# A change to a kernel

A Trainium2 kernel in raw Bass. Each change is traced through the code before it is run; then its result is given, and at the end why.

## The inputs

The reference program's inputs, by name, type and shape:

~~~text
L0_attn_x: float32 [2, 1024, 128]
L0_attn_q_w: float32 [128, 128]
L0_attn_q_b: float32 [128]
L0_attn_k_w: float32 [128, 128]
L0_attn_k_b: float32 [128]
L0_attn_v_w: float32 [128, 128]
L0_attn_v_b: float32 [128]
L0_attn_out_w: float32 [128, 128]
L0_attn_out_b: float32 [128]
L0_attn_proj: float32 [32, 8]
L0_attn_gamma: float32 [128]
L0_attn_beta: float32 [128]
L0_ffn_norm_w: float32 [128]
L0_ffn_wq: float32 [128, 2048]
L0_ffn_keys: float32 [8, 32, 2, 128]
L0_ffn_expert_down: float32 [1024, 128]
L0_ffn_expert_up: float32 [1024, 128]
L1_attn_Wq: float32 [128, 128]
L1_attn_Wk: float32 [128, 128]
L1_attn_Wv: float32 [128, 128]
L1_attn_Wo: float32 [128, 128]
L1_ffn_gate_w: float32 [15, 128]
L1_ffn_fc1_w: float32 [15, 256, 128]
L1_ffn_fc1_b: float32 [15, 256]
L1_ffn_geglu_mult: float32 [15, 128]
L1_ffn_fc2_w: float32 [15, 128, 128]
L1_ffn_fc2_b: float32 [15, 128]
L1_ffn_s_fc1_w: float32 [512, 128]
L1_ffn_s_fc1_b: float32 [512]
L1_ffn_s_geglu_mult: float32 [256]
L1_ffn_s_fc2_w: float32 [128, 256]
L1_ffn_s_fc2_b: float32 [128]
L2_attn_Wq: float32 [2, 128, 128]
L2_attn_Wk: float32 [128, 128]
L2_attn_Wv: float32 [128, 128]
L2_attn_Wo: float32 [128, 256]
L2_ffn_router_weight: float32 [32, 128]
L2_ffn_e_score_bias: float32 [32]
L2_ffn_gate_up_proj: float32 [32, 128, 128]
L2_ffn_down_proj: float32 [32, 128, 64]
L2_ffn_shared_gate_w: float32 [128, 128]
L2_ffn_shared_up_w: float32 [128, 128]
L2_ffn_shared_down_w: float32 [128, 128]
L3_attn_Wq: float32 [128, 1024]
L3_attn_Wk: float32 [128, 1024]
L3_attn_Wv: float32 [128, 1024]
L3_attn_Wg: float32 [128, 1024]
L3_attn_Wa: float32 [128, 16]
L3_attn_ba: float32 [16]
L3_attn_Wo: float32 [1024, 128]
L3_attn_gn_w: float32 [1024]
L3_attn_gn_b: float32 [1024]
L3_ffn_w_gate: float32 [352, 128]
L3_ffn_w_up: float32 [352, 128]
L3_ffn_w_down: float32 [128, 352]
~~~

## The kernel

This version passes the check below. Parts that the changes do not touch are left out, as marked.

~~~python
from contextlib import ExitStack
from itertools import zip_longest
import numpy as np
import concourse.bass as bass
from concourse import mybir
FP32 = mybir.dt.float32
FP32R = mybir.dt.float32r
BF16 = mybir.dt.bfloat16
I32 = mybir.dt.int32
ALU = mybir.AluOpType
ACT = mybir.ActivationFunctionType
AX = mybir.AxisListType
P = 128
B = 2
T = 1024
NT = B * T // P
CT = T // P
GT = 4
NG = NT // GT
# ... lines 20 to 49 left out
COUNTERS = """
# ... lines 51 to 55 left out
    xn_ready_act xn_ready xn_transposed
# ... lines 57 to 61 left out
        self.sem = sem
        self.base = 1
    def at(self, n):
        return self.base + n
    def passed(self, n):
        self.base += n
class Core:
    def __init__(self, nc, ctx):
# ... lines 70 to 79 left out
        self.xn = self.keep("x_norm", [P, NT, P])
# ... lines 81 to 84 left out
        self.ident = self.keep("ident", [P, P])
# ... lines 86 to 93 left out
        return self.ctx.enter_context(self.nc.sbuf_tensor(name, shape, dt))
    def scratch(self, ctx, name, shape, dt=FP32):
        self.names += 1
        return ctx.enter_context(self.nc.sbuf_tensor(f"{name}_{self.names}", shape, dt))
    def counter(self, name):
# ... lines 99 to 105 stand in the diff
    with nc.Block() as block:
        @block.sync
        def _(sp):
            sp.dma_start(k.x[:], x_dram.rearrange("b (c p) d -> p (b c) d", p=P)).then_inc(x_in.sem, 16)
            if load is not None:
                load(sp)
            sp.wait_ge(x_in.sem, x_in.at(16))
        @block.scalar
        def _(act):
            for i, c in enumerate(k.counters[names[0]] for names in k.signals):
                if i % 2 and c is not x_in:
                    act.sem_inc(c.sem, 1)
        @block.vector
        def _(dve):
            for i, c in enumerate(k.counters[names[0]] for names in k.signals):
                if i % 2 == 0 and c is not x_in:
                    dve.sem_inc(c.sem, 1)
        @block.gpsimd
        def _(pool):
            nc.gpsimd.memset(k.ones[:], 1.0)
            nc.gpsimd.drain()
            nc.gpsimd.affine_select(k.ident[:], k.ones[:], pattern=[[1, P]], base=0, channel_multiplier=-1,
# ... lines 128 to 133 stand in the diff
    for t in tiles:
        nc.vector.bn_stats(k.stats[:, t, :], k.x[:, t, :])
    nc.vector.drain()
    for t in tiles:
        nc.vector.bn_aggr(k.mv[:, t, :], k.stats[:, t, :])
    nc.vector.drain()
class Norm:
    ACT_TILE = GT - 1
    def __init__(self, k, ctx, rms_eps=None):
# ... lines 143 to 146 left out
        self.roots = 1 if rms_eps is None else 2
        self.var_ready, self.std_ready, self.affine = [k.counter("norm_" + n) for n in ("var_ready", "std_ready", "affine")]
        self.xn_ready_act, self.xn_ready = k.counter("xn_ready_act"), k.counter("xn_ready")
        self.transposed, self.copied = k.counter("xn_transposed"), k.counter("xnT_copied")
    def moments(self, dve):
# ... lines 152 to 159 left out
        if self.rms_eps is not None:
# ... lines 161 to 170 left out
        nc.vector.scalar_tensor_tensor(shift[:], mv[:, :, 0], -1.0, rstd[:], op0=ALU.mult,
                                       op1=ALU.mult).then_inc(self.affine.sem, 1)
    def vector(self, dve):
        k, nc, mv, rstd = self.k, self.k.nc, self.k.mv, self.rstd
        self.moments(dve)
        for t in range(NT):
            if t % GT == self.ACT_TILE:
                continue
            nc.vector.tensor_scalar(k.xn[:, t, :], k.x[:, t, :], mv[:, t, 0:1], rstd[:, t:t + 1],
                                    ALU.subtract, ALU.mult).then_inc(self.xn_ready.sem, 1)
    def tensor(self, pe, groups=range(NG)):
        k, nc = self.k, self.k.nc
        for g in groups:
            for j in range(GT):
# ... lines 185 to 187 left out
                else:
                    pe.wait_ge(self.xn_ready.sem, self.xn_ready.at(g * (GT - 1) + j + 1))
                ins = nc.tensor.transpose(k.bank[g][:, j * P:(j + 1) * P], k.xn[:, t, :], k.ident[:])
            ins.then_inc(self.transposed.sem, 1)
    def roots_of(self, act):
# ... lines 193 to 196 left out
        act.wait_ge(self.affine.sem, self.affine.at(1))
    def scales(self, act):
        k, nc = self.k, self.k.nc
        self.roots_of(act)
        for t in range(self.ACT_TILE, NT, GT):
            nc.scalar.activation(k.xn[:, t, :], k.x[:, t, :], ACT.Identity, bias=self.shift[:, t:t + 1],
                                 scale=self.rstd[:, t:t + 1]).then_inc(self.xn_ready_act.sem, 1)
    def copy_turned(self, act, g):
        k = self.k
        act.wait_ge(self.transposed.sem, self.transposed.at(g + 1))
        k.nc.scalar.copy(k.xnT[:, g * 512:(g + 1) * 512], k.bank[g][:]).then_inc(self.copied.sem, 1)
    def passed(self, turn=True, act=NG, dve=NT - NG):
        self.var_ready.passed(self.roots)
        self.std_ready.passed(self.roots)
        self.affine.passed(1)
        self.xn_ready.passed(dve)
        self.xn_ready_act.passed(act)
        self.transposed.passed(NG * turn)
        self.copied.passed(NG * turn)
def norm(k, rms_eps=None, load=None, turn=True):
    nc = k.nc
    with ExitStack() as ctx:
        n = Norm(k, ctx, rms_eps)
        block = ctx.enter_context(nc.Block())
        @block.sync
        def _(sp):
            if load is not None:
                load(sp)
        @block.vector
        def _(dve):
            n.vector(dve)
        @block.tensor
        def _(pe):
            if turn:
                n.tensor(pe)
        @block.scalar
        def _(act):
            n.scales(act)
            for g in range(NG if turn else 0):
                n.copy_turned(act, g)
    n.passed(turn)
PK_H, PK_K, PK_TOP = 8, 32, 16
PK_E = PK_K * PK_K
# ... lines 240 to 243 left out
_at = 2 * PK_K
# ... lines 245 to 250 left out
class ProductKeys:
    def __init__(self, k, ctx, x_dram, wqT, keysT, downT, up, norm_w):
        nc = k.nc
        self.simw = k.scratch(ctx, "pk_simw", [P, 2 * PK_H * PK_K])
        self.down = k.scratch(ctx, "pk_down", [P, PK_E])
        self.up = k.scratch(ctx, "pk_up", [P, PK_E // P, P])
        self.pick = k.scratch(ctx, "pk_pick", [P, PK_K, PK_K], FP32R)
        loaded, folded, scaled = k.counter("loaded"), k.counter("pk_folded"), k.counter("pk_scaled")
        self.normed = n_ = Norm(k, ctx, RMS_EPS)
        with ExitStack() as inner:
            wq = k.scratch(inner, "pk_wq", [P, 2 * PK_H, P])
            keys = k.scratch(inner, "pk_keys", [P, 2 * PK_H, PK_K])
            nw = k.scratch(inner, "pk_norm_w", [P, 1])
            def load(sp):
                sp.dma_start(wq[:], wqT.rearrange("(h c) d -> c h d", c=P)).then_inc(loaded.sem, 16)
                sp.dma_start(keys[:], keysT).then_inc(loaded.sem, 16)
# ... lines 267 to 284 stand in the diff
                for h in range(2 * PK_H):
                    ins = nc.tensor.matmul(k.bank[0][:, h * PK_K:(h + 1) * PK_K], wq[:, h, :], keys[:, h, :],
                                           start=True, stop=True)
                ins.then_inc(folded.sem, 1)
            @block.vector
            def _(dve):
                n_.vector(dve)
                dve.wait_ge(loaded.sem, loaded.at(80))
                nc.vector.tensor_scalar(self.down[:], self.down[:], nw[:, 0:1], None, ALU.mult)
                dve.wait_ge(folded.sem, folded.at(1))
                nc.vector.tensor_scalar(self.simw[:], k.bank[0][:], nw[:, 0:1], None,
                                        ALU.mult).then_inc(scaled.sem, 1)
# ... lines 297 to 299 left out
def product_key_ffn(k, pk, load=None):
# ... lines 301 to 312 left out
    with ExitStack() as ctx:
        scaled_before = pk.normed is not None
        n_ = pk.normed if scaled_before else Norm(k, ctx, RMS_EPS)
        pk.normed = None
        sims2 = k.scratch(ctx, "pk_sims", [P, 2, PK_H, 2, PK_K])
        parts2 = k.scratch(ctx, "pk_sim_parts", [P, 2, PK_H, 2, 2 * PK_K], FP32R)
        both = k.scratch(ctx, "pk_sim_both", [P, 2, PK_H, P], FP32R)
        best2 = k.scratch(ctx, "pk_best", [P, 2, PK_H, 2, PK_BEST])
        not_best2 = k.scratch(ctx, "pk_not_best", [P, 2, PK_H, PK_K])
# ... lines 322 to 331 left out
        block = ctx.enter_context(nc.Block())
        @block.sync
        def _(sp):
            if load is not None:
                load(sp)
        sums_ps, comb_ps, low_ps, high_ps = k.banks[:, 0:4, :], k.bank[4:6], k.bank[6], k.bank[7]
        half_of = lambda e: slice(e * HALF, (e + 1) * HALF)
        heads_of = lambda e: slice(e * HEADS, (e + 1) * HEADS)
        @block.gpsimd
        def _(pool):
            def split_low(i):
                pool.wait_ge(sim_high.sem, sim_high.at(i + 1))
                nc.gpsimd.tensor_tensor(parts2[:, i % 2, :, 1, :], sims2[:, i % 2].rearrange("p h a k -> p h (a k)"),
                                        parts2[:, i % 2, :, 0, :].bitcast(FP32), ALU.subtract).then_inc(sim_low.sem, 1)
            def add_rects(i):
                best, cand = best2[:, i % 2], cand2[:, i % 2]
                for i0, i1, j0, j1, at in PK_RECTS:
                    m, n = i1 - i0, j1 - j0
                    ins = nc.gpsimd.tensor_tensor(
                        cand[:, :, at:at + m * n].rearrange("p h (i j) -> p h i j", i=m),
                        best[:, :, 0, i0:i1].unsqueeze(3).to_broadcast([P, PK_H, m, n]),
                        best[:, :, 1, j0:j1].unsqueeze(2).to_broadcast([P, PK_H, m, n]), ALU.add)
                return ins
            def add_candidates(i):
                sims, best, cand = sims2[:, i % 2], best2[:, i % 2], cand2[:, i % 2]
                pool.wait_ge(best_ready.sem, best_ready.at(i + 1))
                nc.gpsimd.tensor_tensor(not_best2[:, i % 2], sims[:, :, 1, :], best[:, :, 1, 0:1].to_broadcast([P, PK_H, PK_K]),
                                        ALU.subtract).then_inc(below.sem, 1)
# ... lines 360 to 407 left out
        def _(pe):
            def project(i):
                if i <= 1:
                    pe.wait_ge(n_.copied.sem, n_.copied.at(NG if i else 1))
# ... lines 412 to 418 left out
            def turn(i, e):
                to = (low_ps, high_ps)[e]
# ... lines 421 to 733 left out
        self.func, self.biased = func, biased
# ... lines 735 to 743 left out
class ExpertInputs:
# ... lines 745 to 755 left out
    def load(self, sp):
# ... lines 757 to 759 left out
        if self.key_bias is not None:
            sp.dma_start(self.key_bias[:], key_bias_dram.to_broadcast([P, m.experts])).then_inc(self.loaded.sem, 16)
# ... lines 762 to 781 left out
def experts_ffn(k, ew, load_next=None):
# ... lines 783 to 793 left out
    (var_ready, std_ready, affine, xn_ready_act, xn_ready, transposed, copied, logits, shifted, exped, comb_ready, comb_t,
# ... lines 795 to 804 left out
    group_of = lambda g: slice(g * 512, (g + 1) * 512)
# ... lines 806 to 809 left out
    with ExitStack() as ctx:
# ... lines 811 to 822 left out
        block = ctx.enter_context(nc.Block())
# ... lines 824 to 829 left out
        over = lambda a, n: a.unsqueeze(2).to_broadcast([P, n, E])
        product_of = lambda i: hid[:, i, :] if i < AHEAD else prod_ps[i % 2]
        @block.sync
        def _(sp):
            def store_comb(g):
                sp.wait_ge(comb_out.sem, comb_out.at(g + 1))
                sp.dma_start(k.comb_dram[0:C, group_of(g)], comb_rows[0:C, g % 2, :]).then_inc(stored.sem, 16)
            def spread_comb(i):
                g, u = divmod(i, U)
                if u == 0:
                    sp.wait_ge(stored.sem, stored.at(16 * (g + 1)))
                if i >= COMB_SLOTS:
                    sp.wait_ge(weighted.sem, weighted.at(i - COMB_SLOTS + 1))
                for h in range(m.halves):
                    rows = slice(h * P // m.halves, (h + 1) * P // m.halves)
                    c = u * m.halves + h
                    sp.dma_start(comb[rows, i % COMB_SLOTS, :], k.comb_dram[c:c + 1, group_of(g)]
                                 .to_broadcast([P // m.halves, 512])).then_inc(comb_in[i % COMB_SLOTS].sem, 16)
            store_comb(0)
            for i in range(ALL):
                if i in STORE:
                    store_comb(STORE[i])
                spread_comb(i)
                if i == U // 2 and load_next is not None:
                    load_next(sp)
        @block.gpsimd
        def _(pool):
            def leave_low(u):
                pool.wait_ge(w_high.sem, w_high.at(u + 1))
                nc.gpsimd.tensor_tensor(low[:, u, :], raw[:, u, 0:3 * P], high[:, u, :].bitcast(FP32),
                                        ALU.subtract).then_inc(w_low_pool.sem, 1)
            def split_hidden(i):
# ... lines 862 to 867 stand in the diff
                for u in range(EARLY):
                    leave_low(u)
            for i in range(ALL):
                if new and EARLY + i < POOL_UNITS:
                    leave_low(EARLY + i)
                split_hidden(i)
        @block.tensor
        def _(pe):
            def turn_x(g):
                for j in range(GT):
# ... lines 878 to 880 left out
                    else:
                        pe.wait_ge(xn_ready.sem, xn_ready.at(g * (GT - 1) + j + 1))
                    ins = nc.tensor.transpose(norm_ps[g][:, j * P:(j + 1) * P], k.xn[:, t, :], k.ident[:])
                ins.then_inc(transposed.sem, 1)
            def route(g):
                if g == 0 and new:
                    pe.wait_ge(inp.loaded.sem, inp.loaded.at(16 * inp.loads))
                pe.wait_ge(copied.sem, copied.at(g + 1))
                for j in range(GT):
                    t = g * GT + j
                    to = logits_ps[0][:, j, :] if g == 0 else logits_ps[1][:, t - GT, :]
                    ins = nc.tensor.matmul(to, k.xnT[:, t * P:(t + 1) * P], gate[:], start=True, stop=True)
                if g in (0, NG - 1):
                    ins.then_inc(logits.sem, 1)
            def turn_comb(g):
# ... lines 896 to 902 left out
                for j in range(GT):
                    ins = nc.tensor.transpose(comb_t_ps[g][:, j * P:(j + 1) * P], tok[:, g * GT + j, :], k.ident[:])
                ins.then_inc(comb_t.sem, 1)
            def project(to, col, i):
# ... lines 907 to 909 left out
                nc.tensor.matmul(to, w_hi, x_high[:, tokens], start=True, stop=False)
                nc.tensor.matmul(to, w_hi, x_low[:, tokens], start=False, stop=False)
                return nc.tensor.matmul(to, w_lo, x_high[:, tokens], start=False, stop=True)
# ... lines 913 to 932 left out
            def project_down(i):
                g, u = divmod(i, U)
                to = out_ps[g % 2]
# ... lines 936 to 947 left out
                nc.tensor.matmul(to, w_hi, hid_low[:, i % HB, :], start=False, stop=(u == U - 1)).then_inc(down.sem, 1)
# ... lines 949 to 973 left out
        def _(act):
# ... lines 975 to 977 left out
            def read_x(g):
                act.wait_ge(transposed.sem, transposed.at(g + 1))
                nc.scalar.copy(k.xnT[:, group_of(g)], norm_ps[g]).then_inc(copied.sem, 1)
# ... lines 981 to 1014 left out
            act.wait_ge(affine.sem, affine.at(1))
# ... lines 1016 to 1052 left out
        def _(dve):
            def normalise(g):
                for t in range(g * GT, g * GT + ACT_TILE):
                    nc.vector.tensor_scalar(k.xn[:, t, :], k.x[:, t, :], k.mv[:, t, 0:1], rstd[:, t:t + 1],
                                            ALU.subtract, ALU.mult).then_inc(xn_ready.sem, 1)
            def leave_x_low(g):
                dve.wait_ge(x_rounded.sem, x_rounded.at(g + 1))
                nc.vector.tensor_tensor(x_low[:, group_of(g)], norm_ps[g], x_high[:, group_of(g)].bitcast(FP32),
                                        ALU.subtract).then_inc(x_low_ready.sem, 1)
            ranked = ex if key_bias is None else key
            def shift_logits(half, tiles):
# ... lines 1064 to 1067 left out
                nc.vector.tensor_tensor(lg[:, ts, :], logits_ps[half], over(st[:, ts], n),
                                        ALU.subtract).then_inc(shifted.sem, 1)
# ... lines 1070 to 1110 left out
            def leave_low(u):
                dve.wait_ge(w_high.sem, w_high.at(u + 1))
                nc.vector.tensor_tensor(low[:, u, :], raw[:, u, 0:3 * P], high[:, u, :].bitcast(FP32),
                                        ALU.subtract).then_inc(w_low_dve.sem, 1)
# ... lines 1115 to 1147 left out
            nc.vector.scalar_tensor_tensor(shift[:], k.mv[:, :, 0], -1.0, rstd[:], op0=ALU.mult,
                                           op1=ALU.mult).then_inc(affine.sem, 1)
# ... lines 1150 to 1213 left out
def favor_attention(k, a):
# ... lines 1215 to 1219 left out
    (loaded, set_up, proj, squared, maps, features, v_ps, v_out, scores, masked, sums, sums_out, k_tok, k_tok_out,
     state_ps, state_new, sums_tok, attn, attn_t, attn_t_out, out, res, val_set, var_ready, std_ready, rstd_ready, final,
     biased) = [k.counter(n) for n in names]
    H, D, M, G, V, NGR = FV_H, FV_D, FV_M, FV_G, FV_V, FV_GR
    SLOTS = 3
    with ExitStack() as ctx:
        n_ = Norm(k, ctx)
        s = lambda name, shape: k.scratch(ctx, "fv_" + name, shape)
        qkw, vw, ow = s("qkw", [P, 2, P]), s("vw", [P, P]), s("ow", [P, P])
        qkb, vb, ob = s("qkb", [P, 2]), s("vb", [P, P]), s("ob", [P, P])
        projw = s("projw", [P, 2, P])
        gamma, beta = s("gamma", [P, P]), s("beta", [P, P])
        log_scale, own = s("log_scale", [P, 1]), s("own", [P, G])
# ... lines 1233 to 1235 left out
        val, prod = s("val", [P, SLOTS, H, V]), s("prod", [P, 2, G, NGR, P])
# ... lines 1237 to 1242 left out
        rows = ((vb, "fv_vb"), (ob, "fv_ob"), (gamma, "fv_gamma"), (beta, "fv_beta"))
        n_loads, n_rows = 16 * len(loads), 16 * len(rows)
        rows_loaded = k.counter("rows_loaded")
        block = ctx.enter_context(nc.Block())
# ... lines 1247 to 1250 left out
        tokens = lambda n: slice(n * P, (n + 1) * P)
        group = lambda g: slice(g * 512, (g + 1) * 512)
        part = lambda h: slice(h * M, (h + 1) * M)
# ... lines 1254 to 1259 left out
        def _(sp):
            for to, name in loads:
                sp.dma_start(to[:], a[name]).then_inc(loaded.sem, 16)
            for to, name in rows:
                sp.dma_start(to[:], a[name].to_broadcast([P, P])).then_inc(rows_loaded.sem, 16)
        @block.gpsimd
        def _(pool):
            def spread_values(n):
                pool.wait_ge(v_out.sem, v_out.at(n // GT + 1))
                if n >= SLOTS:
# ... lines 1270 to 1275 stand in the diff
                xs = k.xn[:, tiles, :]
                pool.wait_ge(rstd_ready.sem, rstd_ready.at(i + 1))
                nc.gpsimd.tensor_tensor(xs, xs, mv[:, tiles, 0:1].to_broadcast(shape), ALU.subtract)
                nc.gpsimd.drain()
                nc.gpsimd.tensor_tensor(xs, xs, gamma[:].unsqueeze(1).to_broadcast(shape), ALU.mult)
                nc.gpsimd.drain()
                nc.gpsimd.tensor_tensor(xs, xs, rstd[:, tiles].unsqueeze(2).to_broadcast(shape), ALU.mult)
                nc.gpsimd.drain()
# ... lines 1284 to 1303 stand in the diff
                    if n == ENDS[i] + 1:
                        finish(i)
        @block.tensor
        def _(pe):
            def project(i, g):
                pe.wait_ge(n_.copied.sem, n_.copied.at(max(g, i) + 1))
                if g >= 1:
                    pe.wait_ge(squared.sem, squared.at(2 * g + i - 1))
                nc.tensor.matmul(proj_ps[i][:], qkw[:, i, :], k.xnT[:, group(g)], start=True, stop=True).then_inc(proj.sem, 1)
            def project_values(g):
                pe.wait_ge(n_.copied.sem, n_.copied.at(max(g, 2) + 1))
# ... lines 1315 to 1319 left out
            def map_features(i, g):
                n = 2 * g + i
                pe.wait_ge(squared.sem, squared.at(n + 1))
# ... lines 1323 to 1329 left out
            def turn_keys(n):
# ... lines 1331 to 1333 left out
                else:
                    pe.wait_ge(n_.copied.sem, n_.copied.at(NG))
                for g in range(NGR):
                    ins = nc.tensor.transpose(key_ps[:, tokens(g)], feats[:, 1, g, tokens(n)], k.ident[:])
# ... lines 1338 to 1354 left out
            def add_tile(n):
# ... lines 1356 to 1360 left out
                for g in range(NGR):
                    for h in range(G):
                        ins = nc.tensor.matmul(sum_ps[part(h), tokens(g)], val[:, n % SLOTS, g * G + h, :],
# ... lines 1364 to 1387 left out
            def turn_attention(n):
                pe.wait_ge(attn.sem, attn.at(n + 1))
                nc.tensor.transpose(tok_ps[:, 0:P], at_tok[:].rearrange("p h d -> p (h d)"), k.ident[:]).then_inc(attn_t.sem, 1)
# ... lines 1391 to 1466 left out
        def _(dve):
            def square(i, g):
# ... lines 1469 to 1471 left out
                nc.vector.tensor_tensor(sq[:, i, :], lin[:, i, :], lin[:, i, :], ALU.mult).then_inc(squared.sem, 1)
            def read_values(g):
# ... lines 1474 to 1476 left out
                nc.vector.tensor_tensor(values[:, g * GT:(g + 1) * GT, :], v_bank[:].rearrange("p (t d) -> p t d", t=GT),
                                        vb[:].unsqueeze(1).to_broadcast([P, GT, P]), ALU.add).then_inc(v_out.sem, 1)
            def mask(n):
# ... lines 1480 to 1482 left out
                for h in range(0, G, 2):
                    ins = nc.vector.tensor_tensor(prod[:, n % 2, h:h + 2, :, :].rearrange("p h g n -> p (h g) n"),
                                                  k.banks[:, 4 + h:6 + h, :].rearrange("p h (g n) -> p (h g) n", n=P),
                                                  k.causal[:].unsqueeze(1).to_broadcast([P, 2 * NGR, P]), ALU.mult)
                ins.then_inc(masked.sem, 1)
            def renew_state(n):
                dve.wait_ge(state_ps.sem, state_ps.at(turned(n) + 1))
                nc.vector.tensor_tensor(state[:],
                                        state_bank[:, 0:NGR * V].rearrange("p (g v) -> p g v", v=V).unsqueeze(2)
                                        .to_broadcast([P, NGR, G, V]),
                                        own[:].unsqueeze(1).unsqueeze(3).to_broadcast([P, NGR, G, V]),
                                        ALU.mult).then_inc(state_new.sem, 1)
            def divide(n):
                dve.wait_ge(sums_tok.sem, sums_tok.at(n + 1))
                both = tok_ps[:].rearrange("p (h v) -> p h v", h=H)
                nc.vector.reciprocal(rec[:], both[:, :, D])
                nc.vector.drain()
# ... lines 1500 to 1505 stand in the diff
                nc.vector.drain()
                nc.vector.bn_stats(stats[:, n, :], k.xn[:, n, :])
            def spread_of(i):
                nc.vector.drain()
# ... lines 1510 to 1523 left out
            square(1, 0)
            for g in range(NG):
                read_values(g)
                if g + 1 < NG:
# ... lines 1528 to 1534 stand in the diff
                    mask(n + 1)
                if n >= 1:
                    read_output(n - 1)
                for i in range(POOLED):
# ... lines 1539 to 1557 left out
            for t in last:
                nc.vector.scalar_tensor_tensor(k.xn[:, t, :], k.xn[:, t, :], mv[:, t, 0:1], gamma[:], op0=ALU.subtract,
                                               op1=ALU.mult)
            nc.vector.drain()
            for t in last:
                nc.vector.scalar_tensor_tensor(k.x[:, t, :], k.xn[:, t, :], rstd[:, t:t + 1], k.x[:, t, :], op0=ALU.mult,
                                               op1=ALU.add)
            nc.vector.drain()
            measure(k, last)
    k.measured = True
    n_.passed()
# ... lines 1569 to 1575 stand in the diff
    for sig in (v_ps, v_out):
        sig.passed(NG)
    for sig in (proj, squared, maps, features):
        sig.passed(2 * NG)
    for sig in (scores, masked, sums, sums_out, sums_tok, attn, attn_t, attn_t_out, out, res, val_set):
# ... lines 1581 to 1585 left out
def position_attention(k, a):
# ... lines 1587 to 1591 left out
    H, D = PO_H, PO_D
    QK = 3
    with ExitStack() as ctx:
        s = lambda name, shape: k.scratch(ctx, "po_" + name, shape)
        n_ = Norm(k, ctx)
# ... lines 1597 to 1602 left out
        block = ctx.enter_context(nc.Block())
# ... lines 1604 to 1611 left out
        def _(sp):
            sp.dma_start(w[:], a["po_w"]).then_inc(loaded.sem, 16)
            sp.dma_start(wo[:], a["po_wo"]).then_inc(loaded.sem, 16)
            sp.dma_start(angle[:], a["po_angle"]).then_inc(loaded.sem, 16)
        @block.gpsimd
        def _(pool):
            def multiply(c):
                pool.wait_ge(qkv_out.sem, qkv_out.at(c + 1))
                if c >= 2:
                    pool.wait_ge(weights.sem, weights.at(c - 1))
                q, key = qk[:, c % QK, :, 0:P], qk[:, c % QK, :, P:2 * P]
                nc.gpsimd.tensor_tensor(prod[:, c % 2], q.unsqueeze(2).to_broadcast([P, B, B, P]),
                                        key.unsqueeze(1).to_broadcast([P, B, B, P]), ALU.mult).then_inc(prod_ready.sem, 1)
            def weigh(c):
                pool.wait_ge(weights.sem, weights.at(c + 1))
                if c >= 2:
                    pool.wait_ge(attn_t.sem, attn_t.at(c - 1))
                nc.gpsimd.tensor_tensor(weighted_v[:, c % 2].rearrange("p a j (h d) -> p a (j h) d", d=D),
                                        sim[:, c % 2].rearrange("p a j h -> p a (j h)").unsqueeze(3)
                                        .to_broadcast([P, B, B * H, D]),
                                        v[:, c % QK].rearrange("p j (h d) -> p (j h) d", d=D).unsqueeze(1)
                                        .to_broadcast([P, B, B * H, D]), ALU.mult).then_inc(weighted.sem, 1)
            for c in range(CT + 1):
                if c < CT:
                    multiply(c)
                if c >= 1:
                    weigh(c - 1)
        @block.tensor
        def _(pe):
            def turn_x(c):
                pe.wait_ge(n_.xn_ready.sem, n_.xn_ready.at(B * (c + 1)))
# ... lines 1643 to 1684 left out
        def _(act):
            def read_x(c):
                act.wait_ge(x_t.sem, x_t.at(c + 1))
                nc.scalar.copy(xT(c), x_ps(c)).then_inc(x_t_out.sem, 1)
            def read(c):
                act.wait_ge(qkv.sem, qkv.at(c + 1))
                if c >= QK:
                    act.wait_ge(weighted.sem, weighted.at(c - QK + 1))
                nc.scalar.activation(qk[:, c % QK], qkv_ps(c)[:, :, 0:2 * P], ACT.Relu)
                nc.scalar.copy(v[:, c % QK], qkv_ps(c)[:, :, 2 * P:3 * P]).then_inc(qkv_out.sem, 1)
            def read_turned(c):
                act.wait_ge(attn_t.sem, attn_t.at(c + 1))
                if c >= 2:
                    act.wait_ge(out.sem, out.at(c - 1))
                nc.scalar.copy(at_T[:, c % 2].rearrange("p b d -> p (b d)"), attn_ps).then_inc(attn_t_out.sem, 1)
            n_.roots_of(act)
            read_x(0)
            read_x(1)
            for c in range(CT + 2):
                if c < CT:
                    read(c)
                if c >= 2:
                    read_turned(c - 2)
                if c + 2 < CT:
                    read_x(c + 2)
        @block.vector
        def _(dve):
# ... lines 1712 to 1730 left out
            def add(c):
                dve.wait_ge(out.sem, out.at(c + 1))
                xs = k.x[:, c::CT, :]
# ... lines 1734 to 1739 left out
            for c in range(CT):
                for t in pair(c):
                    nc.vector.tensor_scalar(k.xn[:, t, :], k.x[:, t, :], k.mv[:, t, 0:1], n_.rstd[:, t:t + 1],
                                            ALU.subtract, ALU.mult).then_inc(n_.xn_ready.sem, 1)
# ... lines 1744 to 1749 left out
    n_.passed(turn=False, act=0, dve=NT)
# ... lines 1751 to 1756 left out
def rope_attention(k, a, f4):
# ... lines 1758 to 1764 left out
    H, R = RO_H, RO_H + 1
    SCALE = float(P) ** -0.5
    with ExitStack() as ctx:
        s = lambda name, shape, dt=FP32: k.scratch(ctx, "ro_" + name, shape, dt)
        w, wv, wo = s("w", [P, R, 2, P]), s("wv", [P, P]), s("wo", [P, H, P])
        cos, sin = s("cos", [P, T]), s("sin", [P, T])
        ident16, mask16 = s("ident16", [P, P], BF16), s("mask16", [P, P], BF16)
# ... lines 1772 to 1780 left out
        def load(sp):
            sp.dma_start(w[:], a["ro_w"]).then_inc(loaded.sem, 16)
            for to, name in ((cos, "ro_cos"), (sin, "ro_sin")):
                sp.dma_start(to[:, 0:512], a[name][:, 0:512]).then_inc(first_in.sem, 16)
            sp.dma_start(wv[:], a["ro_wv"]).then_inc(rest_in.sem, 16)
            for to, name in ((cos, "ro_cos"), (sin, "ro_sin")):
                sp.dma_start(to[:, 512:T], a[name][:, 512:T]).then_inc(rest_in.sem, 16)
            sp.dma_start(wo[:], a["ro_wo"]).then_inc(rest_in.sem, 16)
        norm(k, load=load)
        block = ctx.enter_context(nc.Block())
# ... lines 1791 to 1795 left out
        def _(pool):
            f4.clear(pool)
            nc.gpsimd.drain()
            nc.gpsimd.memset(zeros[:], 0.0)
            nc.gpsimd.tensor_copy(ident16[:], k.ident[:])
            nc.gpsimd.drain()
            nc.gpsimd.affine_select(mask16[:], zeros[:], pattern=[[-1, P]], base=0, channel_multiplier=1,
                                    compare_op=ALU.is_ge, fill=-BIG).then_inc(set_up.sem, 1)
            with pool.Fori(0, B) as b:
                pool.wait_ge(v_ps.sem, v_ps.at(b))
                nc.gpsimd.tensor_copy(xb[:], k.xnT[:, bass.ts(b, T)]).then_inc(x_in.sem, 1)
            f4.round(pool)
        @block.tensor
        def _(pe):
            pe.wait_ge(loaded.sem, loaded.at(16))
            pe.wait_ge(set_up.sem, set_up.at(1))
            with pe.Fori(0, B) as b:
# ... lines 1813 to 1829 left out
                def score(u):
# ... lines 1831 to 1835 left out
                    for i, width in halves(qt):
                        to = bank[2 * (u % 2) + i]
# ... lines 1838 to 1893 left out
        def _(act):
            with act.Fori(0, B) as b:
                act.wait_ge(v_ps.sem, v_ps.at(b + 1))
                act.wait_ge(summed.sem, summed.at(U * b))
                for i in range(2):
                    ins = nc.scalar.copy(v[:, 4 * i:4 * i + 4, :].rearrange("p c d -> p (c d)"), bank[6 + i][:])
                ins.then_inc(v_out.sem, 1)
                def exponentiate(u):
                    qt, h = divmod(u, H)
                    act.wait_ge(maxed.sem, maxed.at(U * b + u + 1))
                    if u >= 2:
                        act.wait_ge(probs_t.sem, probs_t.at(U * b + u - 1))
                    for i, width in halves(qt):
                        ins = nc.scalar.activation(probs[:, u % 2, i * 512:i * 512 + width], bank[2 * (u % 2) + i][:, 0:width],
                                                   ACT.Exp, bias=nmx[:, u % 2:u % 2 + 1], scale=SCALE,
                                                   accum_out=sums[:, u % 4, i:i + 1])
                    ins.then_inc(exped.sem, 1)
                def read_high(u):
                    qt, h = divmod(u, H)
                    act.wait_ge(probs_t.sem, probs_t.at(U * b + u + 1))
                    act.wait_ge(summed.sem, summed.at(U * b + u - 1))
                    width = halves(qt)[1][1]
                    nc.scalar.copy(probsT[:, u % 2, 4:4 + width // P, :].rearrange("p c d -> p (c d)"),
                                   bank[5][:, 0:width]).then_inc(high_out.sem, 1)
                for u in range(U + 4):
                    if u >= 3 and (u - 3) % H == H - 1:
                        act.wait_ge(out_t.sem, out_t.at(CT * b + (u - 3) // H + 1))
                        nc.scalar.copy(o_T[:], bank[7][:, 0:H * P]).then_inc(out_t_out.sem, 1)
                    if u < U:
                        exponentiate(u)
                    if H * 4 <= u - 1 < U:
                        read_high(u - 1)
            f4.read_turned(act)
            k.load_square_root(act)
        @block.vector
        def _(dve):
            f4.find_scales(dve)
            dve.wait_ge(first_in.sem, first_in.at(32))
            with dve.Fori(0, B) as b:
                n = 0
                for half in range(2):
                    if half == 1:
                        dve.wait_ge(rest_in.sem, rest_in.at(64))
                    cols = slice(half * 512, (half + 1) * 512)
# ... lines 1938 to 2048 left out
class Fp4Weights:
# ... lines 2050 to 2053 left out
        self.rows = k.scratch(ctx, "f4_rows", [P, 2, 3, P])
        self.cols = k.scratch(ctx, "f4_cols", [P, F4_I])
        self.k, self.dram, self.loaded = k, a, k.counter("f4_loaded")
    def load(self, sp):
        for i, name in enumerate(("f4_gate", "f4_upw")):
            for c, (at, n) in enumerate(F4_CHUNKS):
                sp.dma_start(self.rows[0:n, i, c, :], self.dram[name][at:at + n, :]).then_inc(self.loaded.sem, 16)
        sp.dma_start(self.cols[:], self.dram["f4_downw"]).then_inc(self.loaded.sem, 16)
# ... lines 2062 to 2064 left out
    def clear(self, pool):
        self.k.nc.gpsimd.memset(self.rows[F4_CHUNKS[2][1]:P, :, 2, :], 0.0).then_inc(self.k.counter("f4_cleared").sem, 1)
# ... lines 2067 to 2108 left out
        for c, (at, n) in enumerate(F4_CHUNKS):
# ... lines 2110 to 2116 left out
        for c, (at, n) in enumerate(F4_CHUNKS):
            nc.scalar.copy(self.down[0:n, c, :], k.bank[2][0:n, c * P:(c + 1) * P])
    def passed(self):
        self.loaded.passed(16 * 7)
        for name, n in (("f4_cleared", 1), ("f4_scaled", 2), ("f4_rounded", 2), ("f4_turned", 1)):
            self.k.counter(name).passed(n)
def fp4_ffn(k, f4, last):
# ... lines 2124 to 2128 left out
    S = 2
# ... lines 2130 to 2133 left out
    with ExitStack() as ctx:
        s = lambda name, shape: k.scratch(ctx, "f4_" + name, shape)
        n_ = Norm(k, ctx)
# ... lines 2137 to 2141 left out
        block = ctx.enter_context(nc.Block())
# ... lines 2143 to 2146 left out
        def _(pool):
            def round_x(g):
                f = f_x[g % 2]
                pool.wait_ge(x_up.sem, x_up.at(g + 1))
                nc.gpsimd.tensor_tensor(f.near[:], f.near[:], f.step[:].bitcast(FP32), ALU.subtract)
                nc.gpsimd.drain()
                nc.gpsimd.tensor_tensor(blocked(x_of(g)), blocked(f.near[:]), over(f.scale[:]),
                                        ALU.mult).then_inc(x_rounded.sem, 1)
            def round_hidden(i):
                f = f_h[i % 2]
                pool.wait_ge(h_up.sem, h_up.at(i + 1))
                nc.gpsimd.tensor_tensor(f.near[:], f.near[:], f.step[:].bitcast(FP32), ALU.subtract)
                nc.gpsimd.drain()
                if i >= 2:
                    pool.wait_ge(h_t.sem, h_t.at(i - 1))
                nc.gpsimd.tensor_tensor(blocked(hq_of(i)), blocked(f.near[:]), over(f.scale[:]),
                                        ALU.mult).then_inc(h_rounded.sem, 1)
            for g in range(3):
                round_x(g)
            for i in range(NS - 1):
                round_hidden(i)
                if i == 1:
                    round_x(3)
# ... lines 2170 to 2257 left out
        def _(dve):
# ... lines 2259 to 2280 left out
            def add(i):
                dve.wait_ge(out.sem, out.at(i + 1))
                xs = k.x[:, i * S:(i + 1) * S, :].rearrange("p t d -> p (t d)")
# ... lines 2284 to 2309 left out
    n_.passed(turn=False, act=NT - ON_DVE, dve=0)
# ... lines 2311 to 2330 left out
    nc.tensor.matmul(to, w_high, x_high, start=True, stop=False)
    nc.tensor.matmul(to, w_high, x_low, start=False, stop=False)
    return nc.tensor.matmul(to, w_low, x_high, start=False, stop=True)
def decay_heads(k, a, x_parts, values, stats):
    nc = k.nc
    D, NP, H = DE_D, DE_PAIRS, DE_H
# ... lines 2337 to 2340 left out
    (loaded, x_high, x_low, wv_high_ready, wv_low_ready, tables, logits, absolute, soft, alpha_ready, cum, diff, decays,
# ... lines 2342 to 2352 left out
    CUM_HIGH, CUM_LOW, DEC_HIGH, DEC_LOW = [slice(i * H, (i + 1) * H) for i in range(4)]
    with ExitStack() as ctx:
        n_ = Norm(k, ctx)
        s = lambda name, shape, dt=FP32: k.scratch(ctx, "dh_" + name, shape, dt)
        wa, ba = s("wa", [P, H]), s("ba", [P, H])
        wv = s("wv", [P, NP * P])
        wv_high, wv_low = s("wv_high", [P, NP * P], FP32R), s("wv_low", [P, NP * P], FP32R)
# ... lines 2360 to 2362 left out
        cols = s("cols", [P, NT, P])
        rows = s("rows", [P, NT * P], FP32R)
        pick_scores, pick_queries = s("pick_scores", [P, H, P], FP32R), s("pick_queries", [P, H, D], FP32R)
        ident16, mask16 = s("ident16", [P, P], BF16), s("mask16", [P, 512], BF16)
# ... lines 2367 to 2371 left out
        vd = wv[:].rearrange("p (a t n) -> p a t n", a=2, t=GT)
        ex = k.xnT[:].rearrange("p (a h n) -> p a h n", a=2, h=2)
        pr = k.xn[:].rearrange("p (a h t) d -> p a h (t d)", a=2, h=2)
        st = s("states", [P, B, CT, P])
        G = NP * B
# ... lines 2377 to 2379 left out
        wg = cols[:, 0:NP, :].rearrange("p i n -> p (i n)")
        wo = cols[:, NP:2 * NP, :]
# ... lines 2382 to 2384 left out
        SLOTS = NP * NG
        AHEAD = 4
        block = ctx.enter_context(nc.Block())
# ... lines 2388 to 2395 left out
        def _(sp):
            sp.dma_start(wa[:], a["de_wa"]).then_inc(loaded.sem, 16)
            sp.dma_start(ba[:], a["de_ba"].to_broadcast([P, H])).then_inc(loaded.sem, 16)
            sp.dma_start(wv[:], a["de_wv"]).then_inc(loaded.sem, 16)
            sp.dma_start(w[:], a["de_w"]).then_inc(qk_loaded.sem, 16)
            sp.wait_ge(rows_ps.sem, rows_ps.at(NG))
            sp.dma_start(wg, a["de_wg"]).then_inc(out_loaded.sem, 16)
            sp.dma_start(wo, a["de_wo"].rearrange("(c p) d -> p c d", p=P)).then_inc(out_loaded.sem, 16)
            sp.dma_start(gn_w, a["de_gn_w"]).then_inc(out_loaded.sem, 16)
            sp.dma_start(gn_b, a["de_gn_b"]).then_inc(out_loaded.sem, 16)
# ... lines 2406 to 2419 stand in the diff
            def split_weights(p):
                pool.wait_ge(w_high_ready.sem, w_high_ready.at(p + 1))
                nc.gpsimd.tensor_tensor(w_low[:, p % 2, :], w[:, p, :], w_high[:, p % 2, :].bitcast(FP32),
                                        ALU.subtract).then_inc(w_low_ready.sem, 1)
            def decay_values(n):
                p, q, g = place(n)
                if n >= 2:
                    pool.wait_ge(state_ps.sem, state_ps.at(n - 1))
                nc.gpsimd.tensor_tensor(
                    vd[:, n % 2, :, :].rearrange("p t (h d) -> p t h d", h=2),
                    values[:, p, g * 512:(g + 1) * 512].rearrange("p (t h d) -> p t h d", t=GT, h=2),
                    rest[:, g * GT:(g + 1) * GT, 2 * p:2 * p + 2].unsqueeze(3).to_broadcast([P, GT, 2, D]),
                    ALU.mult).then_inc(v_decayed.sem, 1)
            split_weights(0)
            pool.wait_ge(v_act.sem, v_act.at(NT))
            pool.wait_ge(v_dve.sem, v_dve.at(NT))
            pool.wait_ge(rest_ready.sem, rest_ready.at(1))
            for n in range(NU):
                decay_values(n)
                if n % NG == 1 and n // NG + 1 < NP:
                    split_weights(n // NG + 1)
            pool.wait_ge(wg_high_ready.sem, wg_high_ready.at(1))
            nc.gpsimd.tensor_tensor(wv_low[:], wg, wv_high[:].bitcast(FP32), ALU.subtract).then_inc(wg_low_ready.sem, 1)
        @block.tensor
        def _(pe):
            def make_logits(g):
                pe.wait_ge(n_.copied.sem, n_.copied.at(g + 1))
# ... lines 2447 to 2455 left out
            def turn_decays():
                pe.wait_ge(cols_ready.sem, cols_ready.at(1))
                for t in range(NT):
                    ins = nc.tensor.transpose(bank[t // GT][:, (t % GT) * P:(t % GT + 1) * P], cols[:, t, :],
                                              k.ident[:])
                    if t % GT == GT - 1:
                        ins.then_inc(rows_ps.sem, 1)
            def project_values(t):
                g = t // GT
                if t == 0:
                    pe.wait_ge(wv_low_ready.sem, wv_low_ready.at(1))
# ... lines 2467 to 2469 left out
                tokens = slice(t * P, (t + 1) * P)
                for c in range(2):
# ... lines 2472 to 2477 left out
                    half_w = slice(c * 512, (c + 1) * 512)
                    multiply_parts(nc, value_banks[m % 3][:], [part[:, tokens] for part in x_parts],
                                   (wv_high[:, half_w], wv_low[:, half_w])).then_inc(v_ps.sem, 1)
# ... lines 2481 to 2499 left out
            def spread_query_decay(n):
                p, q, g = place(n)
                pe.wait_ge(qk_ready.sem, qk_ready.at(2 * n + 1))
                nc.tensor.matmul(query_ps[:], pick_queries[:, 2 * p:2 * p + 2, :].rearrange("p h d -> p (h d)"),
                                 rows[:, g * 512:(g + 1) * 512], start=True, stop=True).then_inc(query_decay.sem, 1)
# ... lines 2505 to 2513 left out
            def score(n):
                if n >= 1:
                    pe.wait_ge(weighted.sem, weighted.at(2 * n))
                for j in range(GT):
                    at = slice(j * P, (j + 1) * P)
                    for h in range(2):
                        own = slice(h * D, (h + 1) * D)
# ... lines 2521 to 2617 left out
        def _(act):
# ... lines 2619 to 2658 left out
            nc.scalar.copy(wv_high[:], wv[:]).then_inc(wv_high_ready.sem, 1)
# ... lines 2660 to 2676 left out
            for h in range(2):
                own = slice(h * D, (h + 1) * D)
# ... lines 2679 to 2683 left out
            for m in range(10, 2 * NT, 2):
                read_values(m)
                if m in (24, 26):
                    i = (m - 24) // 2
                    act.wait_ge(rows_ps.sem, rows_ps.at(i + 1))
                    nc.scalar.copy(rows[:, i * 512:(i + 1) * 512], bank[i][:]).then_inc(rows_act.sem, 1)
            tanh_half(0)
            read_keys(0)
            for n in range(NU):
# ... lines 2693 to 2701 left out
                if n == NU - NG:
                    act.wait_ge(out_loaded.sem, out_loaded.at(80))
                    nc.scalar.copy(wv_high[:], wg).then_inc(wg_high_ready.sem, 1)
# ... lines 2705 to 2717 left out
        def _(dve):
# ... lines 2719 to 2796 left out
            def add(g):
                dve.wait_ge(out.sem, out.at(NP * (g + 1)))
                xs = k.x[:, g * GT:(g + 1) * GT, :].rearrange("p t d -> p (t d)")
                nc.vector.tensor_tensor(xs, xs, out_banks[g % 2][:], ALU.add).then_inc(added.sem, 1)
# ... lines 2801 to 2803 left out
            for g in range(NG):
                part = slice(g * 512, (g + 1) * 512)
                dve.wait_ge(x_high.sem, x_high.at(g + 1))
                dve.wait_ge(n_.copied.sem, n_.copied.at(g + 1))
                nc.vector.tensor_tensor(x_parts[1][:, part], bank[g][:], x_parts[0][:, part].bitcast(FP32),
                                        ALU.subtract).then_inc(x_low.sem, 1)
# ... lines 2810 to 2821 left out
            nc.vector.scalar_tensor_tensor(la[:], z[:], -1.0, ln[:], op0=ALU.mult, op1=ALU.subtract).then_inc(alpha_ready.sem, 1)
# ... lines 2823 to 2830 left out
            nc.vector.tensor_tensor(cols[:, :, CUM_LOW].bitcast(FP32R), by_tile(gate_bank[:, 0:NT * H]),
                                    cols[:, :, CUM_HIGH], ALU.subtract).then_inc(diff.sem, 1)
# ... lines 2833 to 2837 left out
            nc.vector.tensor_tensor(cols[:, :, DEC_LOW].bitcast(FP32R), expcum[:], cols[:, :, DEC_HIGH],
                                    ALU.subtract).then_inc(cols_ready.sem, 1)
            dve.wait_ge(decays.sem, decays.at(2))
            nc.vector.memset(state_bank[:], 0.0).then_inc(tables.sem, 1)
            for m in range(13, 2 * NT, 2):
                read_values(m)
                if m in (25, 27):
                    i = 2 + (m - 25) // 2
                    dve.wait_ge(rows_ps.sem, rows_ps.at(i + 1))
                    nc.vector.tensor_copy(rows[:, i * 512:(i + 1) * 512], bank[i][:]).then_inc(rows_dve.sem, 1)
# ... lines 2848 to 2926 left out
        def _(sp):
            sp.dma_start(out.rearrange("b (c p) d -> p (b c) d", p=P), k.x[:]).then_inc(stored.sem, 16)
            sp.wait_ge(stored.sem, stored.at(16))
# ... lines 2930 to 2942 left out
    mult = np.concatenate([f["L1_ffn_geglu_mult"], f["L1_ffn_s_geglu_mult"].reshape(2, P)])
# ... lines 2944 to 3000 left out
~~~

## The check

Each version is built for the chip and then run in the instruction-level simulator with its race detector on. The run must end, and the outputs must be finite and agree with the reference within bounds. A version can fail by a data race, a semaphore race, a deadlock, NaN or inf, wrong values, a read of memory that it has not written, or a refusal by the build. The simulator fills memory that was never written with NaN and refuses most reads of bytes that still belong to an earlier tile.

## Change 1, to the kernel above

~~~diff
--- before.py
+++ after.py
@@ -99,7 +99,7 @@
         return self.counters[name]
     def load_square_root(self, act):
         self.nc.scalar.activation(self.unused[:], self.ones[:, 0:1], ACT.Sqrt)
-def constants(k, x_dram, load=None):
+def constants(k, x_dram, load=None, build=None):
     nc = k.nc
     x_in = k.counter("x_in")
     x_in.base = 0
@@ -128,6 +128,9 @@
                                     compare_op=ALU.is_equal, fill=0.0)
             nc.gpsimd.affine_select(k.causal[:], k.ones[:], pattern=[[1, P]], base=0, channel_multiplier=-1,
                                     compare_op=ALU.is_ge, fill=0.0)
+            if build is not None:
+                nc.gpsimd.drain()
+                build()
     x_in.passed(16)
 def measure(k, tiles):
     nc = k.nc
@@ -267,18 +270,16 @@
                 sp.dma_start(nw[:], norm_w).then_inc(loaded.sem, 16)
                 sp.dma_start(self.down[:], downT).then_inc(loaded.sem, 16)
                 sp.dma_start(self.up[:], up.rearrange("(c p) d -> p c d", p=P)).then_inc(loaded.sem, 16)
-            constants(k, x_dram, load)
+            def build():
+                for at in range(0, P, PK_K):
+                    rows = slice(at, at + PK_K)
+                    own = k.ident[rows, rows].unsqueeze(1 + (at // PK_K + 1) % 2).to_broadcast([PK_K, PK_K, PK_K])
+                    nc.gpsimd.tensor_tensor(self.pick[rows, :, :], own, own, ALU.mult)
+            constants(k, x_dram, load, build)
             block = inner.enter_context(nc.Block())
             @block.scalar
             def _(act):
                 n_.scales(act)
-            @block.gpsimd
-            def _(pool):
-                pool.wait_ge(n_.affine.sem, n_.affine.at(1))
-                for at in range(0, P, PK_K):
-                    rows = slice(at, at + PK_K)
-                    own = k.ident[rows, rows].unsqueeze(1 + (at // PK_K + 1) % 2).to_broadcast([PK_K, PK_K, PK_K])
-                    nc.gpsimd.tensor_tensor(self.pick[rows, :, :], own, own, ALU.mult)
             @block.tensor
             def _(pe):
                 pe.wait_ge(loaded.sem, loaded.at(80))
@@ -862,6 +863,7 @@
                 pool.wait_ge(rounded.sem, rounded.at(i + 1))
                 nc.gpsimd.tensor_tensor(hid_low[:, i % HB, :], hid[:, i % HB, :], hid_high[:, i % HB, :].bitcast(FP32),
                                         ALU.subtract).then_inc(hidden.sem, 1)
+            pool.wait_ge(copied.sem, copied.at(1))
             nc.gpsimd.memset(tok[:], 0.0).then_inc(cleared.sem, 1)
             EARLY = POOL_UNITS // 2
             if new:
@@ -1270,6 +1272,9 @@
                     pool.wait_ge(sums.sem, sums.at(n - SLOTS + 2))
                 nc.gpsimd.tensor_copy(val[:, n % SLOTS, :, 0:D],
                                       values[:, n, :].rearrange("p (h d) -> p h d", h=H)).then_inc(val_set.sem, 1)
+            def add_row(to, row, g):
+                xs = to[:, g * GT:(g + 1) * GT, :]
+                return nc.gpsimd.tensor_tensor(xs, xs, row[:].unsqueeze(1).to_broadcast([P, GT, P]), ALU.add)
             def finish(i):
                 tiles = slice(BEGINS[i], ENDS[i])
                 shape = [P, ENDS[i] - BEGINS[i], P]
@@ -1284,20 +1289,25 @@
                 nc.gpsimd.tensor_tensor(k.x[:, tiles, :], k.x[:, tiles, :], xs, ALU.add).then_inc(final.sem, 1)
             nc.gpsimd.memset(log_scale[:], -0.5 * float(np.log(FV_M)))
             nc.gpsimd.memset(own[:], 0.0)
-            nc.gpsimd.memset(val[:], 0.0)
             nc.gpsimd.drain()
             for h in range(G):
                 nc.gpsimd.memset(own[part(h), h:h + 1], 1.0)
                 nc.gpsimd.drain()
+            pool.wait_ge(n_.xn_ready.sem, n_.xn_ready.at(NT - NG))
+            nc.gpsimd.memset(val[:], 0.0)
+            nc.gpsimd.drain()
             nc.gpsimd.memset(val[:, :, :, D:D + 1], 1.0).then_inc(set_up.sem, 1)
             pool.wait_ge(rows_loaded.sem, rows_loaded.at(n_rows))
             pool.wait_ge(n_.transposed.sem, n_.transposed.at(NG))
-            nc.gpsimd.tensor_tensor(k.xn[:], k.xn[:], ob[:].unsqueeze(1).to_broadcast([P, NT, P]), ALU.add).then_inc(biased.sem, 1)
-            nc.gpsimd.tensor_tensor(k.x[:], k.x[:], beta[:].unsqueeze(1).to_broadcast([P, NT, P]), ALU.add)
-            nc.gpsimd.drain()
             for n in range(SLOTS - 1):
                 spread_values(n)
+            pool.wait_ge(squared.sem, squared.at(2 * NG))
+            add_row(k.xn, ob, 0).then_inc(biased.sem, 1)
             for n in range(NT):
+                if n < NG:
+                    add_row(k.x, beta, n)
+                    if n + 1 < NG:
+                        add_row(k.xn, ob, n + 1).then_inc(biased.sem, 1)
                 if n + SLOTS - 1 < NT:
                     spread_values(n + SLOTS - 1)
                 for i in range(POOLED):
@@ -1500,6 +1510,7 @@
                 nc.vector.tensor_tensor(at_tok[:], both[:, :, 0:D], rec[:].unsqueeze(2).to_broadcast([P, H, D]),
                                         ALU.mult).then_inc(attn.sem, 1)
             def read_output(n):
+                dve.wait_ge(biased.sem, biased.at(n // GT + 1))
                 dve.wait_ge(out.sem, out.at(n + 1))
                 nc.vector.tensor_tensor(k.xn[:, n, :], tok_ps[:, P:2 * P], k.xn[:, n, :], ALU.add).then_inc(res.sem, 1)
             def measure_output(n):
@@ -1528,7 +1539,6 @@
                     square(0, g + 1)
                     square(1, g + 1)
             dve.wait_ge(set_up.sem, set_up.at(1))
-            dve.wait_ge(biased.sem, biased.at(1))
             mask(0)
             for n in range(NT):
                 if n + 1 < NT:
@@ -1569,7 +1579,7 @@
     loaded.passed(n_loads)
     rows_loaded.passed(n_rows)
     set_up.passed(1)
-    biased.passed(1)
+    biased.passed(NG)
     for sig in (var_ready, std_ready, rstd_ready):
         sig.passed(len(ENDS))
     final.passed(POOLED)
@@ -2406,14 +2416,15 @@
             sp.dma_start(mean_w, a["de_mean"]).then_inc(out_loaded.sem, 16)
         @block.gpsimd
         def _(pool):
-            nc.gpsimd.tensor_copy(ident16[:], k.ident[:])
+            pool.wait_ge(n_.xn_ready.sem, n_.xn_ready.at(NT - NG))
             nc.gpsimd.memset(cols[:], 0.0)
             nc.gpsimd.drain()
+            pool.wait_ge(wv_high_ready.sem, wv_high_ready.at(1))
+            nc.gpsimd.tensor_tensor(wv_low[:], wv[:], wv_high[:].bitcast(FP32), ALU.subtract).then_inc(wv_low_ready.sem, 1)
+            nc.gpsimd.tensor_copy(ident16[:], k.ident[:])
             nc.gpsimd.affine_select(mask16[:].rearrange("p (g n) -> p g n", g=GT),
                                     cols[:, 0:GT, :], pattern=[[0, GT], [1, P]], base=0,
                                     channel_multiplier=-1, compare_op=ALU.is_ge, fill=-BIG).then_inc(tables.sem, 1)
-            pool.wait_ge(wv_high_ready.sem, wv_high_ready.at(1))
-            nc.gpsimd.tensor_tensor(wv_low[:], wv[:], wv_high[:].bitcast(FP32), ALU.subtract).then_inc(wv_low_ready.sem, 1)
             column = lambda part, n: k.ident[:, part].unsqueeze(2).to_broadcast([P, H, n])
             nc.gpsimd.tensor_tensor(pick_queries[:], column(DEC_HIGH, D), column(DEC_LOW, D), ALU.add)
             nc.gpsimd.tensor_tensor(pick_scores[:], column(CUM_HIGH, P), column(CUM_LOW, P), ALU.add).then_inc(tables.sem, 1)
~~~

### Trace

1. Hunks in order.
 - `constants` gains `build=None`; the Pool program runs `drain()` and `build()` after the `k.causal` select.
 - `ProductKeys`: the four `self.pick` writes move from the second block's Pool program, which waited `affine.at(1)`, into `build`.
 - `experts_ffn` Pool: `copied.at(1)` is waited before `memset(tok)`.
 - `favor_attention` Pool: the `val` memset moves behind `xn_ready.at(NT - NG)`; the two whole-tensor adds become `add_row` per group of four tiles; `squared.at(2 * NG)` is waited; `biased` goes from 1 to NG.
 - `favor_attention` DVE: the wait on `biased` moves into `read_output`; `biased.passed(NG)`.
 - `decay_heads` Pool: the `cols` memset waits `xn_ready`; the `wv_low` subtract moves ahead of `ident16`, `mask16` and the first `tables` increment.

2. `build`: are `self.pick` and `k.ident` present when it runs? `self.pick` is made by `k.scratch(ctx, ...)` before `load` and `build` are defined. Pool runs memset ones, drain, ident select, causal select, the new drain, then for `at` = 0, 32, 64, 96 the multiply of `k.ident[rows, rows]` into `self.pick[rows, :, :]`. Every operand starts on partition `at`, and the drain puts the ident write before the read. The broadcast axis alternates 2, 1, 2, 1 as before. All operands are SBUF, so the PSUM bar on GpSimd does not apply.

3. Removing the second block's Pool program: what went with it? One wait, `n_.affine.at(1)`, and no increment. `roots_of` still waits on that value and `passed` still adds 1. Later readers of `pick` are in later blocks; ident itself is handed over by the end of this same block with no semaphore, so `pick` gets the same handover. Any other caller of `constants` would get `build=None`. This closes.

4. Experts: can Pool's wait on `copied` form a cycle? `copied` 1 comes from ACT `read_x(0)`, which waits `transposed` 1 from `turn_x(0)`, which needs the first three `xn_ready` from DVE `normalise(0)` and one `xn_ready_act`. None of these printed lines waits on `cleared` or `w_low_pool`, which Pool now gives later. `route(g)` waits `copied` with or without `new`, so the increment exists in both cases. The start of the main sequence of PE, ACT and DVE is left out; no printed line closes a cycle.

5. `favor_attention` set-up. `xn_ready.at(12)`: `Norm.vector` increments for 16 tiles less the four with t % 4 == 3, which is 12, and `n_.passed()` adds NT - NG = 12. Then memset `val`, drain, memset of column D with `set_up`. DVE waits `set_up` only after the squares and `read_values`. ACT's wait for `log_scale`, if it uses `set_up`, is left out; a cycle would need it ahead of the roots, and nothing printed says so. Then `spread_values(0)` writes columns 0:D, disjoint from column D and after the drain behind the full memset.

6. Does `squared.at(8)` come without Pool? DVE runs `square(1, 0)`, then for g = 0..3 `read_values(g)` and the two squares of g + 1: eight increments, all ahead of `wait_ge(set_up...)` and `mask(0)`. Pool before this wait has issued `set_up` and `spread_values(0)` and `(1)`, which need `v_out.at(1)` only (n // 4 = 0). `v_out` 1 is from `read_values(0)`. No printed step of that chain waits on `biased`. The wait is met.

7. `biased` count. One increment before the loop, then n = 0, 1, 2 give groups 1, 2, 3: total 4, equal to `biased.passed(NG)`. Only Pool increments it and DVE waits `at(n // 4 + 1)`: tile 0 needs 1, tile 5 needs 2, tile 15 needs 4. Group g's add carries increment g + 1, so each `xn` tile is ready before DVE's read and write of it.

8. Is there a deadlock between Pool's `sums` waits and DVE's `biased` waits? Pool n = 0: `x` group 0, `xn` group 1 (`biased` 2), `spread_values(2)` with no `sums` wait as 2 < 3. n = 1: `xn` group 2 (`biased` 3), then `spread_values(3)` waits `sums.at(2)`. n = 2: `biased` 4, then `sums.at(3)`. DVE calls `mask(0)`, `mask(1)`, `mask(2)`, then `read_output(0)` needing `biased` 1, already given. Tile 4 needs `biased` 2, given before any `sums` wait. Tile 8 needs 3, given before `sums.at(2)` is waited. Tile 12 needs 4, behind only `sums.at(2)`. No cycle.

9. The `k.x` adds: could DVE's final `k.x[:, t, :]` for `last` or Pool's `finish` meet an unfinished `add_row(k.x, beta, 3)`? It is issued at n = 3, with no increment and no drain. The next Pool instruction is `spread_values(5)`'s copy with `val_set`. The Trainium skill's GPSIMD page says each core starts N+1 once its share of N is done, and an instruction completes when all eight cores have; so `val_set` 6 follows the add, and tile 5's sums, output and residual follow `val_set`. `finish` has drains of its own before it adds into `k.x`, on the same partitions. Tile 12 to 15 uses come far later. It is ordered.

10. The same adds against earlier readers: the `k.x` reads of the norm and PE's reads of `xn` end before `transposed` NG, which Pool still waits for. `rows_loaded` still precedes `ob` and `beta`. Shapes: `xs` is [128, 4, 128] and the row is broadcast to [P, GT, P]; they agree.

11. `decay_heads`. Now memset `cols`, drain, wait `wv_high_ready`, `wv_low`, `ident16`, `mask16` select with `tables`. The select reads zeros of `cols` before the increment, so a writer held by that increment stays behind both memset and read. `ident16` precedes it in the queue and is covered by the same increment. Could the later `tables` make a cycle with `wv_high_ready`? The increment is ACT's `copy(wv_high[:], wv[:])`. What precedes it on ACT is left out; the columns written into `cols` derive from `cum`, after logits, soft and `alpha_ready`, and no printed line puts a `tables` wait ahead of that copy.

12. `tables` also has an increment from DVE after `decays.at(2)`. Pool's two increments keep their relative order, and DVE's comes after its own `cols` writes, which need the memset. The hunk adds no new incrementer. `vd`, the view of `wv`, is written by Pool in `decay_values`, behind Pool's waits on `v_act` and `v_dve`; those follow PE's `project_values`, which waits for `wv_low_ready`, the increment on the `wv_low` read.

13. Weighing: counts match, no new operand is illegal, and no printed chain closes on itself. The riskiest new access is the split `xn` add beside DVE's `read_output`, closed by `dve.wait_ge(biased.sem, biased.at(n // GT + 1))`. The residual risk is a cycle through left-out ACT or PE lines for `set_up`, `cleared` or `tables`. The forecast is a pass.

Verdict before the run: it passes the check (chance of passing: 82 in 100).

### Result

The version passed the check. It also gave the right result on a Trainium2 chip.

## Why change 1 passed

A near version failed with a data race:

~~~text
RaceCondition: Single-core race (core 0)
READ(dh_cols_268) without proper synchronization with prior op WRITE(dh_cols_268) which is Pool instruction #861, but this READ is only synchronized with Pool instructions through #860.
Prior Instruction I-22486 :  PL Memset wait:S[xn_ready]>=125 out=[dt.float32@dh_cols_268_set:[[2048, 128], [1, 2048]]] mode=Const constant=0 
[cut]
~~~

From that version to this one:

~~~diff
--- before.py
+++ after.py
@@ -2419,4 +2419,5 @@
             pool.wait_ge(n_.xn_ready.sem, n_.xn_ready.at(NT - NG))
             nc.gpsimd.memset(cols[:], 0.0)
+            nc.gpsimd.drain()
             pool.wait_ge(wv_high_ready.sem, wv_high_ready.at(1))
             nc.gpsimd.tensor_tensor(wv_low[:], wv[:], wv_high[:].bitcast(FP32), ALU.subtract).then_inc(wv_low_ready.sem, 1)
~~~

The place most easily broken is Pool's start in `decay_heads`. `nc.gpsimd.memset(cols[:], 0.0)` fills the tile that `affine_select(mask16...)` later reads through `cols[:, 0:GT, :]`, both on Pool. The change holds the memset behind `xn_ready` and moves the `wv_low` subtract and the `ident16` copy between the two, so the gap looks wide. What orders them is still `nc.gpsimd.drain()` directly after the memset, as in the kernel before the change, where it stood between memset and select.

The near version differs by that one line. Its message names the prior write: the Memset of `dh_cols`, Pool instruction #861, waiting `xn_ready` >= 125, and a READ synchronized with Pool only through #860, one short of the memset. The reader is not named; likely it is the select, the next printed read of `cols` on Pool. The intervening `wait_ge(wv_high_ready...)` waits for ACT's copy and says nothing of the memset.

The rule comes from the message and the one-line diff, taking the select as the reader: place in Pool's queue alone does not order a read behind an earlier Pool write. The Trainium skill's GPSIMD page states a narrower thing, that consecutive Pool instructions are no barrier between cores; here memset and select cover the same 128 partitions. The passing version also gave the right result on a chip; the near version's chip behaviour is not run.

The trace in hindsight. The forecast was right, but no step decided it on the real risk. Step 11 lists "memset `cols`, drain" without saying that the drain is what keeps the select's read behind the memset; it argues only about the later `tables` increment, and step 13 puts the risk in the `xn` add. Step 2 used the same rule correctly for `k.ident`.

Step 6 is false in its count: "the two squares of g + 1: eight increments". `if g + 1 < NG` gives six, and `square(1, 0)` makes seven; the eighth is not printed, though `squared.passed(2 * NG)` needs it.

Steps 4, 5, 11 and 12 rested partly on left-out lines. The pass settles their doubts over cycles through `cleared`, `set_up` and `tables`.

To carry over. When Pool instructions are moved between a Pool write and a later Pool read of the same tile, check that a drain, or a wait on the completion of the writer or of a later Pool compute instruction, still stands between them; a wait on another engine's semaphore does not replace it unless that increment is itself ordered behind the write's completion.
